# A change to a kernel

A Trainium2 kernel in raw Bass. Each change is traced through the code before it is run; then its result is given, and at the end why.

## The reference

~~~python
import numpy as np
import jax
import jax.numpy as jnp
def _softmax(x, axis=-1):
    return jax.nn.softmax(x, axis=axis)
def _gelu(x):
    return jax.nn.gelu(x, approximate=True)
def _silu(x):
    return jax.nn.silu(x)
def _sigmoid(x):
    return jax.nn.sigmoid(x)
def _layernorm(x, axis=-1, eps=1e-05):
    m = jnp.mean(x, axis=axis, keepdims=True)
    v = jnp.var(x, axis=axis, keepdims=True)
    return (x - m) / jnp.sqrt(v + eps)
def _scatter_add(tgt, idx, src, axis=0):
    return tgt.at[idx].add(src)
def _segment_sum(src, seg, n):
    return jax.ops.segment_sum(src, seg, n)
kernel_name = 'mk_cond_resid_d2_seqx_r8_14b6c7'
def setup_inputs(seed: int=0):
    np.random.seed(seed)
    _w = jnp.asarray
    def _rec_inputs():
        import jax
        import jax.numpy as jnp
        _rk = jax.random.key(seed)
        x = -0.000125 + 0.9999 * jax.random.normal(jax.random.fold_in(_rk, 1), (64, 32, 512), jnp.float32)
        _lenS = 32 - jax.random.randint(jax.random.fold_in(_rk, 7), (64,), 0, max(1, 32 // 4) + 1, jnp.int32)
        _lenS2 = 32 - jax.random.randint(jax.random.fold_in(_rk, 8), (64,), 0, max(1, 32 // 4) + 1, jnp.int32)
        itok_B_6_15 = jax.random.randint(jax.random.fold_in(_rk, 11), (64,), 6, 16, jnp.int32)
        itok_B_3_7 = jax.random.randint(jax.random.fold_in(_rk, 12), (64,), 3, 8, jnp.int32)
        return (x, itok_B_6_15, itok_B_3_7)
    x, itok_B_6_15, itok_B_3_7 = _rec_inputs()
    def _L0_cond_setup():
        import jax, jax.numpy as jnp
        import numpy as np
        B, S, D_IN, D_OUT = (4, 256, 512, 512)
        RANK, MAX_LORAS = (16, 32)
        key = jax.random.key(seed)
        ks = jax.random.split(key, 6)
        x = jax.random.normal(ks[0], (B, S, D_IN), dtype=jnp.float32)
        adapter_ids = jax.random.randint(ks[1], (B,), 0, MAX_LORAS)
        base_weight = jax.random.normal(ks[2], (D_OUT, D_IN), dtype=jnp.float32) * D_IN ** (-0.5)
        base_bias = jax.random.normal(ks[3], (D_OUT,), dtype=jnp.float32) * 0.01
        lora_A_w = jax.random.normal(ks[4], (MAX_LORAS, RANK, D_IN), dtype=jnp.float32) * D_IN ** (-0.5)
        lora_B_w = jax.random.normal(ks[5], (MAX_LORAS, D_OUT, RANK), dtype=jnp.float32) * RANK ** (-0.5)
        return {'x': x, 'adapter_ids': adapter_ids, 'base_weight': base_weight, 'base_bias': base_bias, 'lora_A_w': lora_A_w, 'lora_B_w': lora_B_w}
    _L0_cond_all = _L0_cond_setup()
    _L0_cond_in = {k: v for k, v in _L0_cond_all.items() if k in ('base_weight', 'base_bias', 'lora_A_w', 'lora_B_w')}
    del _L0_cond_all
    def _L1_cond_setup():
        import jax, jax.numpy as jnp
        import numpy as np
        RANK = 16
        ALPHA = 16.0
        SCALING = ALPHA / RANK
        N_ADAPTERS = 8
        IN_F = 512
        OUT_F = 512
        BATCH = 4
        SEQ = 256
        key = jax.random.key(seed)
        kx, ka, kb, ki = jax.random.split(key, 4)
        x = jax.random.normal(kx, (BATCH, SEQ, IN_F), dtype=jnp.float32)
        A = jax.random.normal(ka, (N_ADAPTERS, OUT_F, RANK), dtype=jnp.float32) * 0.02
        B = jax.random.normal(kb, (N_ADAPTERS, RANK, IN_F), dtype=jnp.float32) * 0.02
        adapter_ids = jax.random.randint(ki, (BATCH,), 0, N_ADAPTERS, dtype=jnp.int32)
        return {'x': x, 'A': A, 'B': B, 'adapter_ids': adapter_ids}
    _L1_cond_all = _L1_cond_setup()
    _L1_cond_in = {k: v for k, v in _L1_cond_all.items() if k in ('A', 'B')}
    del _L1_cond_all
    return {'x': x, 'itok_B_6_15': itok_B_6_15, 'itok_B_3_7': itok_B_3_7, 'L0_cond_base_weight': _L0_cond_in['base_weight'], 'L0_cond_base_bias': _L0_cond_in['base_bias'], 'L0_cond_lora_A_w': _L0_cond_in['lora_A_w'], 'L0_cond_lora_B_w': _L0_cond_in['lora_B_w'], 'L1_cond_A': _L1_cond_in['A'], 'L1_cond_B': _L1_cond_in['B']}
def reference(x, itok_B_6_15, itok_B_3_7, L0_cond_base_weight, L0_cond_base_bias, L0_cond_lora_A_w, L0_cond_lora_B_w, L1_cond_A, L1_cond_B):
    import jax
    import jax.numpy as jnp
    def _L0_cond_ref(x, adapter_ids, base_weight, base_bias, lora_A_w, lora_B_w):
        import jax, jax.numpy as jnp
        import numpy as np
        B, S, D_IN, D_OUT = (4, 256, 512, 512)
        RANK, MAX_LORAS = (16, 32)
        result = jnp.einsum('bsd,od->bso', x, base_weight) + base_bias
        A = lora_A_w[adapter_ids]
        Bw = lora_B_w[adapter_ids]
        h = jnp.einsum('bsd,brd->bsr', x, A)
        lora_out = jnp.einsum('bsr,bor->bso', h, Bw)
        result = result + lora_out
        return result.astype(x.dtype)
    def _L1_cond_ref(x, A, B, adapter_ids):
        import jax, jax.numpy as jnp
        import numpy as np
        RANK = 16
        ALPHA = 16.0
        SCALING = ALPHA / RANK
        N_ADAPTERS = 8
        IN_F = 512
        OUT_F = 512
        BATCH = 4
        SEQ = 256
        B_sel = B[adapter_ids]
        A_sel = A[adapter_ids]
        Bx = jnp.einsum('bni,bri->bnr', x, B_sel)
        out = jnp.einsum('bnr,bor->bno', Bx, A_sel)
        return out * SCALING
    x = x + _L0_cond_ref(x, itok_B_6_15, L0_cond_base_weight, L0_cond_base_bias, L0_cond_lora_A_w, L0_cond_lora_B_w)
    x = x + _L1_cond_ref(x, L1_cond_A, L1_cond_B, itok_B_3_7)
    return x
_drawn_inputs = setup_inputs
def setup_inputs(seed=0):
    import zlib
    import numpy as np
    out = dict(_drawn_inputs(seed))
    spreads = {}
    factors = {'L0_cond_base_bias': 8.0}
    for name, (base, spread) in spreads.items():
        noise = np.random.default_rng([zlib.crc32(name.encode()), seed]).standard_normal(out[name].shape)
        drawn = base * np.exp(spread * noise) if base else spread * noise
        out[name] = jnp.asarray(drawn.astype(out[name].dtype))
    for name, factor in factors.items():
        out[name] = (out[name] * factor).astype(out[name].dtype)
    return out
~~~

## The kernel

This version passes the check below. Parts that the changes do not touch are left out, as marked.

~~~python
from contextlib import ExitStack
import concourse.bass as bass
from concourse import mybir
F32 = mybir.dt.float32
F32R = mybir.dt.float32r
I32 = mybir.dt.int32
U32 = mybir.dt.uint32
ALU = mybir.AluOpType
ACT = mybir.ActivationFunctionType
P = 128
B, S, D = 64, 32, 512
R = 16
N0, N1 = 32, 8
C = D // P
NB = P // S
NBLK = B * S // P
SLOTS = 3
X_SLOTS = 3
WARM_UPS = 6
FILLERS = 2
L0, L1 = 0, 1
HI, LO = 0, 1
GROUPS = (N0 + N1) * R // P
G_COL, BB_COL = D, D + P
ROW = BB_COL + 4
X_GROUPS = ((0, 1), (1, 2), (2, 3), (3, 4), (4, 6), (6, 8), (8, 12), (12, 16))
GATHERS = 4
ROW_BLOCKS = 3
def two_lora_layers(nc, x, ids0, ids1, weight, bias, lora_a, lora_b, l1_a, l1_b, out):
# ... lines 30 to 33 left out
    with ctx:
        def sb(name, shape, dtype=F32):
            return ctx.enter_context(nc.sbuf_tensor(name, shape, dtype))
        def sem(name):
            return ctx.enter_context(nc.semaphore(name))
# ... lines 39 to 42 left out
        a_rows = sb("a_rows", [P, C, D])
# ... lines 44 to 55 left out
        b1_cols = sb("b1_cols", [P, C, P])
        bw_by_rank = sb("bw_by_rank", [P, R, P])
        a1_by_rank = sb("a1_by_rank", [P, R, P])
        row_ends = sb("row_ends", [P, GROUPS, ROW - D])
        ids_all_f = sb("ids_all_f", [P, 2, NBLK, NB])
        rank_mask = sb("rank_mask", [P, 2, NB])
        row_of_rank = sb("row_of_rank", [P, 2, NB], I32)
        row_of_rank_f = sb("row_of_rank_f", [P, 2, NB])
        row_terms = sb("row_terms", [P, NBLK, 2, NB])
        row_sums = sb("row_sums", [P, NBLK])
        rows = sb("rows", [P, NBLK], U32)
        bias_b1_terms = sb("bias_b1_terms", [P, D])
        gathered_rows = sb("gathered_rows", [P, GATHERS, ROW])
        xt = sb("xt", [P, X_SLOTS, C, 2, P], F32R)
        up_rows = sb("up_rows", [P, 2, 2, D], F32R)
        g_sel = sb("g_sel", [P, 2, NB, 2, R])
        u_own = sb("u_own", [P, P])
        u_sel = sb("u_sel", [P, 2, 2, P], F32R)
        warm = sb("warm", [P, P])
        y = sb("y", [P, SLOTS, D])
        psum = ctx.enter_context(nc.psum_tensor("psum", [P, 8, D], F32))
        banks = [psum[:, i, :] for i in range(8)]
        HALF = D // 2
        SLOT_BANK = (3, 5, 1)
        U, XT = banks[0], banks[7]
        u_blocks = U[:, P:2 * P]
        u_now = U[:, 0:P]
        W_LEFT, D_AT, U_AT = (0, P), (P + D, 0), ((1, HALF), (0, 0))
        def bank_of(k, half):
            return banks[SLOT_BANK[k % SLOTS] + half]
        def products(k):
            at, left = SLOT_BANK[k % SLOTS], W_LEFT[k % 2]
            return psum[:, at:at + 2, left:left + HALF]
        def u_of(k):
            half, left = U_AT[k % 2]
            return bank_of(k, half)[:, left:left + P]
        by_rank_dram = nc.dram_tensor("by_rank", (GROUPS * P, ROW), F32, kind="Internal").ap()
        ids_in, ids_all_in, a_in, bw_in = sem("ids_in"), sem("ids_all_in"), sem("a_in"), sem("bw_in")
        w_in = [sem(f"w_in_{oc}") for oc in range(C)]
        a1_in, b1_in, bias_in = sem("a1_in"), sem("b1_in"), sem("bias_in")
        table_stored = sem("table_stored")
        x_loaded = [sem(f"x_loaded_{g}") for g in range(len(X_GROUPS))]
        gathered = [sem(f"gathered_{s}") for s in range(GATHERS)]
        y_stored = [sem(f"y_stored_{s}") for s in range(SLOTS)]
        pool_step, zeros_ready = sem("pool_step"), sem("zeros_ready")
        ident_ready, masks_ready = sem("ident_ready"), sem("masks_ready")
        bw_by_rank_ready, a1_by_rank_ready = sem("bw_by_rank_ready"), sem("a1_by_rank_ready")
        rows_step, rows_ready, warm_ready = sem("rows_step"), sem("rows_ready"), sem("warm_ready")
        a1_zeroed = sem("a1_zeroed")
        filled, act_drained, dve_drained = sem("filled"), sem("act_drained"), sem("dve_drained")
        w_plus, ids_f_ready = sem("w_plus"), sem("ids_f_ready")
        w_chunked = [sem(f"w_chunked_{oc}") for oc in range(C)]
        bias_b1_step, bias_b1_ready = sem("bias_b1_step"), sem("bias_b1_ready")
        xt_filled, u_filled, gh_filled, out_filled = sem("xt_filled"), sem("u_filled"), sem("gh_filled"), sem("out_filled")
        xt_hi_ready, xt_lo_ready = sem("xt_hi_ready"), sem("xt_lo_ready")
        sel0_ready, sel1_ready = sem("sel0_ready"), sem("sel1_ready")
        up_hi_ready, up_ready = sem("up_hi_ready"), sem("up_ready")
        g_ready = sem("g_ready")
        u_blocks_ready, u_own_ready = sem("u_blocks_ready"), sem("u_own_ready")
        u_hi_ready, u_ready = sem("u_hi_ready"), sem("u_ready")
        y_ready = sem("y_ready")
        FILL_BANK = {"b1": 0, "w0": 1, "w1": 2, "w2": 5, "w3": 6, "c1": 4, "bw0": 0, "bw1": 1, "bw2": 2,
                     "bw3": 5, "g": 6, "a0": 1, "a1": 2, "a2": 5, "a3": 0}
        FILLS = list(FILL_BANK)
        ACT_DRAINS = ["w0", "w1", "w2", "w3", "c1", "g", "a0", "a1", "a2", "a3"]
        DVE_DRAINS = ["b1", "w0", "w1", "w2", "w3", "bw0", "bw1", "bw2", "bw3", "c1", "a0", "a1", "a2", "a3"]
        def fill_of(name):
            return banks[FILL_BANK[name]]
        def wait_filled(engine, name):
            engine.wait_ge(filled, FILLS.index(name) + 1)
        def wait_drained(engine, name):
            if name in ACT_DRAINS:
                engine.wait_ge(act_drained, ACT_DRAINS.index(name) + 1)
            if name in DVE_DRAINS:
                engine.wait_ge(dve_drained, DVE_DRAINS.index(name) + 1)
        def chunk(rows_of, c):
            return rows_of.rearrange("p (m c) -> p c m", c=C)[:, c, :]
        def x_group(k):
            return [g for g, (first, end) in enumerate(X_GROUPS) if first <= k < end][0]
        def store_by_rank(queue, by_rank_part, n, row, c):
            view = by_rank_dram[row:row + n * R, c * P:(c + 1) * P].rearrange("(n r) o -> n r o", r=R)
            step = P // n
            queue.dma_start(view, by_rank_part[bass.ds(c * step // C, n, step=step), :, :]).then_inc(table_stored, 16)
        block = ctx.enter_context(nc.Block())
        @block.sync
        def _(sp):
            def load_x(group):
                first, end = X_GROUPS[group]
                if first < ROW_BLOCKS:
                    sp.dma_start(x_rows[:, first, :], x_blocks[first, :, :]).then_inc(x_loaded[group], 16)
                    return
                for g in range(P // S):
                    sp.dma_start(x_squares[g * S:(g + 1) * S, first * NB:end * NB, :],
                                 x_squares_of[g, :, first * NB:end * NB, :]).then_inc(x_loaded[group], 16)
# ... lines 150 to 152 left out
                sp.dma_start(w_rows[:, oc, :], w_view[:, oc, :]).then_inc(w_in[oc], 16)
            load_x(0)
            sp.dma_start(bw_rows[:, :, :], lora_b.rearrange("n (c p) r -> (n c) p r", p=P)).then_inc(bw_in, 16)
            sp.dma_start(a_rows[:, :, :], lora_a.rearrange("(g n) r d -> (n r) g d", g=C)).then_inc(a_in, 16)
            load_x(1)
            sp.wait_ge(a1_zeroed, 1)
            sp.dma_start(a1_rows[bass.ds(0, N1 * C, step=P // (N1 * C)), :, :],
                         l1_a.rearrange("n (c p) r -> (n c) p r", p=P)).then_inc(a1_in, 16)
            load_x(2)
            for layer, ids_of in ((L0, ids0), (L1, ids1)):
                sp.dma_start(ids_all[:, layer, :, :].rearrange("p k b -> p (k b)"),
                             ids_of.rearrange("(a k) -> a k", a=1).to_broadcast([P, B])).then_inc(ids_all_in, 16)
            sp.dma_start(bias_all[:, :], bias.rearrange("(a n) -> a n", a=1).to_broadcast([P, D])).then_inc(bias_in, 16)
            sp.wait_ge(bw_by_rank_ready, 2)
            for c in range(C):
                store_by_rank(sp, bw_by_rank, N0, 0, c)
            sp.wait_ge(a1_by_rank_ready, 2)
            for c in range(C):
                store_by_rank(sp, a1_by_rank, N1, N0 * R, c)
            sp.wait_ge(zeros_ready, 2)
            sp.wait_ge(bias_b1_ready, 1)
            wait_drained(sp, "g")
            sp.dma_start(by_rank_dram.rearrange("(g p) c -> p g c", p=P)[:, :, D:ROW], row_ends[:, :, :]).then_inc(table_stored, 16)
            load_x(3)
            for k in range(NBLK - 1):
                if k in (0, 1, 3, 6):
                    load_x(4 + (0, 1, 3, 6).index(k))
                sp.wait_ge(y_ready, k + 1)
                sp.dma_start(out_blocks[k, :, :], y[:, k % SLOTS, :]).then_inc(y_stored[k % SLOTS], 16)
# ... lines 182 to 189 left out
        def adapters_of(engine, k, layer):
            _, values = nc.values_load_multi_w_load_instructions(
                ids[0:1, layer, k * NB:(k + 1) * NB], engines=[engine.engine], min_val=0,
                max_val=(N0, N1)[layer] - 1,
                skip_runtime_bounds_check_because="the inputs index the adapter tables")
            return values
        @block.gpsimd
        def _(pool):
# ... lines 198 to 217 left out
                nc.gpsimd.affine_select(out=g_sel[:, s, :, :, :], in_=g_sel[:, s, :, :, :],
                                        compare_op=ALU.not_equal, fill=1.0, base=0, pattern=[[-1, P]],
                                        channel_multiplier=1).then_inc(masks_ready, 1)
            nc.gpsimd.memset(row_ends[:, :, BB_COL - D:ROW - D], 0.0).then_inc(zeros_ready, 1)
            nc.gpsimd.tensor_copy(row_ends[:, GROUPS - 1, 0:P], ident[:, :]).then_inc(zeros_ready, 1)
            pool.wait_ge(w_plus, C)
            nc.gpsimd.tensor_copy(w_chunks[:, C - 1, :, :],
# ... lines 225 to 255 left out
                                    in1=row_terms[:, :, L0, 1:2], op=ALU.add).then_inc(rows_step, 1)
            pool.wait_ge(rows_step, 8)
            nc.gpsimd.tensor_copy(rows[:, :], row_sums[:, :]).then_inc(rows_ready, 1)
            def gather(k):
                if k >= GATHERS:
                    pool.wait_ge(up_ready, k - GATHERS + 1)
                    pool.wait_ge(g_ready, k - GATHERS + 1)
                    pool.wait_ge(u_own_ready, k - GATHERS + 1)
                nc.gpsimd.indirect_dma_start(out=gathered_rows[:, k % GATHERS, :], out_offset=None, in_=by_rank_dram[:, :],
                                             in_offset=bass.IndirectOffsetOnAxis(ap=rows[:, k:k + 1], axis=0),
                                             ).then_inc(gathered[k % GATHERS], 16)
            def g_select(k):
                n1 = adapters_of(pool, k, L1)
                pool.wait_ge(gathered[k % GATHERS], 16 * (k // GATHERS) + 16)
                if k >= 2:
                    pool.wait_ge(gh_filled, k - 1)
                for b in range(NB):
                    last = nc.gpsimd.tensor_tensor(
                        out=g_sel[:, k % 2, b, L1, :], in0=gathered_rows[:, k % GATHERS, bass.ds(n1[b] * R + G_COL, R)],
                        in1=batch_mask[:, b, 0:R], op=ALU.mult)
                last.then_inc(g_ready, 1)
            def up_low(k):
                pool.wait_ge(up_hi_ready, k + 1)
                nc.gpsimd.tensor_tensor(out=up_rows[:, k % 2, LO, :], in0=gathered_rows[:, k % GATHERS, 0:D],
                                        in1=up_rows[:, k % 2, HI, :], op=ALU.subtract).then_inc(up_ready, 1)
            pool.wait_ge(rows_ready, 1)
            pool.wait_ge(ids_in, 32)
            pool.wait_ge(masks_ready, 4)
            pool.wait_ge(table_stored, (2 * C + 1) * 16)
            gather(0)
            gather(1)
            gather(2)
            for k in range(NBLK):
                g_select(k)
                up_low(k)
                if k + 3 < NBLK:
                    gather(k + 3)
        HALVES = ((HI, HI), (HI, LO), (LO, HI))
        @block.tensor
        def _(pe):
            pe.wait_ge(warm_ready, 1)
            def keep_warm(n):
                for _ in range(n):
                    nc.tensor.matmul(XT[:, 0:P], warm[:, :], warm[:, :], start=True, stop=True)
            keep_warm(WARM_UPS)
            pe.wait_ge(ident_ready, 1)
            def w_fill(oc):
                pe.wait_ge(w_plus, oc + 1)
                for c in range(C):
                    last = nc.tensor.transpose(fill_of(f"w{oc}")[:, c * P:(c + 1) * P],
                                               chunk(w_rows[:, oc, :], c), ident[:, :])
                last.then_inc(filled, 1)
            def c1_part(oc):
                pe.wait_ge(w_chunked[oc], 1)
                for c in range(C):
                    last = nc.tensor.matmul(fill_of("c1")[:, c * P:(c + 1) * P], w_chunks[:, oc, c, :], b1_cols[:, oc, :],
                                            start=(oc == 0 and c == 0), stop=(oc == C - 1), skip_group_check=True)
                if oc == C - 1:
                    last.then_inc(filled, 1)
            def base(k, chunks, halves=range(2)):
                left = W_LEFT[k % 2]
                regions = [(left, left + HALF, P), (left, left + HALF, P + HALF)]
                at_half, at = U_AT[k % 2]
                start = min(at, left)
                regions[at_half] = (start, start + HALF + P, min(D_AT[k % 2], P + at_half * HALF))
                for c in chunks:
                    for n, (x_part, w_part) in enumerate(HALVES):
                        for half in halves:
                            start, end, col = regions[half]
                            last = nc.tensor.matmul(bank_of(k, half)[:, start:end], xt[:, k % X_SLOTS, c, x_part, :],
                                                    wd[:, w_part, c, col:col + end - start],
                                                    start=(c == 0 and n == 0), stop=(c == C - 1 and n == 2))
                if C - 1 in chunks and U_AT[k % 2][0] in halves:
                    last.then_inc(u_filled, 1)
            def x_fill(k):
                if k >= 1:
                    pe.wait_ge(xt_lo_ready, k)
                pe.wait_ge(x_loaded[x_group(k)], 16)
                for c in range(C):
                    last = nc.tensor.transpose(XT[:, c * P:(c + 1) * P], chunk(x_rows[:, k, :], c), ident[:, :])
                last.then_inc(xt_filled, 1)
            def wait_x(k):
                pe.wait_ge(xt_hi_ready, k + 1)
                pe.wait_ge(xt_lo_ready, k + 1)
            def wait_d(k):
                pe.wait_ge(sel0_ready, k + 1)
                pe.wait_ge(sel1_ready, k + 1)
            def wait_slot(k):
                if k >= SLOTS:
                    pe.wait_ge(y_ready, k - SLOTS + 1)
            def add_gh(k):
                pe.wait_ge(u_own_ready, k + 1)
                pe.wait_ge(g_ready, k + 1)
                nc.tensor.matmul(u_now, g_sel[:, k % 2, :, :, :], u_own[:, :],
                                 start=True, stop=True).then_inc(gh_filled, 1)
            def up(k, by_half=False):
                pe.wait_ge(up_ready, k + 1)
                pe.wait_ge(u_ready, k + 1)
                for half in range(2):
                    for u_part, r_part in HALVES:
                        last = nc.tensor.matmul(products(k)[:, half, :], u_sel[:, k % 2, u_part, :],
                                                up_rows[:, k % 2, r_part, half * HALF:(half + 1) * HALF],
                                                start=False, stop=True, skip_group_check=True)
                    if half == 1 or by_half:
                        last.then_inc(out_filled, 1)
            pe.wait_ge(b1_in, 16)
            for c in range(C):
                last = nc.tensor.transpose(fill_of("b1")[:, c * P:(c + 1) * P], b1_rows[:, c * P:(c + 1) * P],
                                           ident[:, :])
            last.then_inc(filled, 1)
            w_fill(0)
            keep_warm(FILLERS)
            wait_drained(pe, "b1")
            c1_part(0)
            w_fill(1)
# ... lines 371 to 384 left out
            wait_x(0)
            wait_drained(pe, "w1")
            base(0, range(C), halves=[0])
            wait_drained(pe, "w3")
            wait_drained(pe, "bw3")
            for g in range(4):
                for oc in range(C):
                    last = nc.tensor.matmul(fill_of("g")[:, g * P:(g + 1) * P], bw_cols[:, oc, g * P:(g + 1) * P],
                                            b1_cols[:, oc, :], start=(oc == 0), stop=(oc == C - 1))
            last.then_inc(filled, 1)
            x_fill(2)
            pe.wait_ge(a_in, 16)
            for g, earlier in enumerate(("bw1", "bw2", "bw3", "bw0")):
                wait_drained(pe, earlier)
# ... lines 399 to 413 left out
            base(1, range(C), halves=[0])
            add_gh(0)
            wait_d(2)
            base(2, [0, 1], halves=[1])
            up(0)
            base(2, [2, 3], halves=[1])
            add_gh(1)
            for k in range(3, NBLK - 1):
                wait_x(k)
# ... lines 423 to 444 left out
        def by_adapter(g):
            return fill_of(f"a{g}").rearrange("p (c n r) -> p n c r", c=C, r=R)
        def w_columns(part, oc):
            return wd[:, part, :, P + oc * P:P + (oc + 1) * P]
        def c1_by_adapter():
            return fill_of("c1").rearrange("p (c n r) -> p n c r", c=C, r=R)
        def chunked(bank):
            return bank.rearrange("p (c m) -> p c m", c=C)
        def selected(k, b, layer):
            col = D_AT[k % 2] + (b * 2 + layer) * R
            return wd[:, :, :, col:col + R]
        @block.scalar
        def _(act):
            def copy(dst, src):
                return nc.scalar.activation(dst, src, ACT.Copy)
            def xt_high(k):
                act.wait_ge(xt_filled, k + 1)
                if k >= X_SLOTS:
                    act.wait_ge(u_filled, k - X_SLOTS + 1)
                copy(xt[:, k % X_SLOTS, :, HI, :], chunked(XT)).then_inc(xt_hi_ready, 1)
            def select(k, layer, n=None):
                ready, table = ((sel0_ready, table0_rounded), (sel1_ready, table1_rounded))[layer]
                n = n or adapters_of(act, k, layer)
                if k >= 2:
                    act.wait_ge(u_filled, k - 1)
                for b in range(NB):
                    last = copy(selected(k, b, layer), table[:, bass.ds(n[b], 1), :, :, :])
                last.then_inc(ready, 1)
            def up_high(k):
                act.wait_ge(gathered[k % GATHERS], 16 * (k // GATHERS) + 16)
                if k >= 2:
                    act.wait_ge(out_filled, k - 1)
                copy(up_rows[:, k % 2, HI, :], gathered_rows[:, k % GATHERS, 0:D]).then_inc(up_hi_ready, 1)
            def u_high(k):
                act.wait_ge(gh_filled, k + 1)
                if k >= 2:
                    act.wait_ge(out_filled, k - 1)
                copy(u_sel[:, k % 2, HI, :], u_now).then_inc(u_hi_ready, 1)
            for layer, ids_of in ((L0, ids0), (L1, ids1)):
                act.dma_start(ids[0:1, layer, :], ids_of.rearrange("(a k) -> a k", a=1)).then_inc(ids_in, 16)
            def w_high(oc):
                wait_filled(act, f"w{oc}")
                copy(w_columns(HI, oc), chunked(fill_of(f"w{oc}"))).then_inc(act_drained, 1)
            act.wait_ge(ids_in, 32)
            first = {(k, layer): adapters_of(act, k, layer) for k in range(2) for layer in (L0, L1)}
            for oc in range(C):
                w_high(oc)
            xt_high(0)
            act.wait_ge(bw_in, 16)
# ... lines 494 to 496 left out
            xt_high(1)
            act.wait_ge(a1_in, 16)
            copy(a1_by_rank[:, 0:R // 2, :], a1_rows[:, :, 0:R // 2].rearrange("p o r -> p r o")).then_inc(a1_by_rank_ready, 1)
            wait_drained(act, "c1")
            select(0, L1, first[0, L1])
            select(1, L1, first[1, L1])
            wait_filled(act, "g")
            copy(row_ends[:, 0:N0 * R // P, 0:P], fill_of("g").rearrange("p (g m) -> p g m", m=P)).then_inc(act_drained, 1)
            xt_high(2)
            for g in range(4):
                wait_filled(act, f"a{g}")
                copy(table0_rounded[:, g * 8:g * 8 + 8, HI, :, :], by_adapter(g)).then_inc(act_drained, 1)
            wait_drained(act, "a3")
            select(0, L0, first[0, L0])
            select(1, L0, first[1, L0])
            select(2, L0)
            select(2, L1)
            up_high(0)
            xt_high(3)
            u_high(0)
            select(3, L0)
            up_high(1)
            select(3, L1)
            u_high(1)
# ... lines 521 to 531 left out
        def _(dve):
            def low(dst, whole, high):
                return nc.vector.tensor_tensor(out=dst, in0=whole, in1=high, op=ALU.subtract)
            def x_turn(k):
                group = x_group(k)
                if k >= 1:
                    dve.wait_ge(xt_lo_ready, k)
                dve.wait_ge(x_loaded[group], 16 * (P // S))
                nc.vector.transpose(out=XT.rearrange("p (c b s) -> p b c s", c=C, b=NB),
                                    in_=x_squares[:, k * NB:(k + 1) * NB, :].rearrange("p b (i c) -> p b c i", c=C),
                                    ).then_inc(xt_filled, 1)
            def xt_low(k):
                dve.wait_ge(xt_hi_ready, k + 1)
                low(xt[:, k % X_SLOTS, :, LO, :], chunked(XT), xt[:, k % X_SLOTS, :, HI, :]).then_inc(xt_lo_ready, 1)
            def turn_u(k):
                dve.wait_ge(u_filled, k + 1)
                if k >= 1:
                    dve.wait_ge(u_own_ready, k)
                nc.vector.transpose(out=u_blocks, in_=u_of(k)).then_inc(u_blocks_ready, 1)
            def own_u(k):
                dve.wait_ge(u_blocks_ready, k + 1)
                dve.wait_ge(gathered[k % GATHERS], 16 * (k // GATHERS) + 16)
                if k >= 1:
                    dve.wait_ge(gh_filled, k)
                nc.vector.scalar_tensor_tensor(out=u_own[:, :], in0=u_blocks,
                                               scalar=gathered_rows[:, k % GATHERS, BB_COL:BB_COL + 1],
                                               in1=batch_mask[:, :, :].rearrange("p b s -> p (b s)"),
                                               op0=ALU.add, op1=ALU.mult).then_inc(u_own_ready, 1)
            def u_low(k):
                dve.wait_ge(u_hi_ready, k + 1)
                low(u_sel[:, k % 2, LO, :], u_now, u_sel[:, k % 2, HI, :]).then_inc(u_ready, 1)
            def finish(k):
                dve.wait_ge(out_filled, k + 1)
                if k >= SLOTS:
                    dve.wait_ge(y_stored[k % SLOTS], 16 * (k // SLOTS))
                nc.vector.tensor_tensor(out=y[:, k % SLOTS, :].rearrange("p (h n) -> p h n", h=2), in0=products(k),
                                        in1=bias_all[:, :].rearrange("p (h n) -> p h n", h=2),
                                        op=ALU.add).then_inc(y_ready, 1)
# ... lines 570 to 572 left out
            def plus(oc):
                dve.wait_ge(w_in[oc], 16)
                diagonal = w_rows[:, oc, oc * P:(oc + 1) * P]
                nc.vector.tensor_tensor(out=diagonal, in0=diagonal, in1=ident[:, :], op=ALU.add).then_inc(w_plus, 1)
            def w_low(oc):
                dve.wait_ge(act_drained, ACT_DRAINS.index(f"w{oc}") + 1)
                low(w_columns(LO, oc), chunked(fill_of(f"w{oc}")), w_columns(HI, oc)).then_inc(dve_drained, 1)
            def lay_chunks(oc):
                dve.wait_ge(w_plus, oc + 1)
                nc.vector.tensor_copy(w_chunks[:, oc, :, :],
                                      w_rows[:, oc, :].rearrange("p (m c) -> p c m", c=C)).then_inc(w_chunked[oc], 1)
            plus(0)
            wait_filled(dve, "b1")
            nc.vector.tensor_copy(b1_cols[:, :, :], chunked(fill_of("b1"))).then_inc(dve_drained, 1)
            lay_chunks(0)
            plus(1)
            lay_chunks(1)
# ... lines 590 to 595 left out
            nc.vector.tensor_copy(bw_by_rank[:, R // 2:R, :],
                                  bw_rows[:, :, R // 2:R].rearrange("p o r -> p r o")).then_inc(bw_by_rank_ready, 1)
            xt_low(0)
            for q in range(4):
                wait_filled(dve, f"bw{q}")
                nc.vector.tensor_copy(bw_cols[:, :, :].rearrange("p c (n r) -> p c n r", r=R)[:, :, :, 4 * q:4 * q + 4],
                                      fill_of(f"bw{q}").rearrange("p (r n c) -> p c n r", n=N0, c=C)).then_inc(dve_drained, 1)
            dve.wait_ge(act_drained, ACT_DRAINS.index("c1") + 1)
            low(table1_rounded[:, :, LO, :, :], c1_by_adapter(), table1_rounded[:, :, HI, :, :]).then_inc(dve_drained, 1)
            xt_low(1)
            dve.wait_ge(ids_all_in, 32)
            nc.vector.tensor_scalar(out=ids_all_f[:, :, :, :], in0=ids_all[:, :, :, :], scalar1=float(R), scalar2=None,
                                    op0=ALU.mult).then_inc(ids_f_ready, 1)
            dve.wait_ge(bias_b1_step, 1)
            dve.wait_ge(zeros_ready, 2)
            nc.vector.reduce_sum(row_ends[:, GROUPS - 1, BB_COL - D:BB_COL - D + 1], bias_b1_terms[:, :],
                                 axis=mybir.AxisListType.X).then_inc(bias_b1_ready, 1)
            xt_low(2)
            for g in range(4):
                dve.wait_ge(act_drained, ACT_DRAINS.index(f"a{g}") + 1)
                low(table0_rounded[:, g * 8:g * 8 + 8, LO, :, :], by_adapter(g),
                    table0_rounded[:, g * 8:g * 8 + 8, HI, :, :]).then_inc(dve_drained, 1)
            dve.wait_ge(masks_ready, 2)
            dve.wait_ge(bias_in, 16)
            turn_u(0)
            x_turn(3)
            own_u(0)
            xt_low(3)
            u_low(0)
            turn_u(1)
            own_u(1)
            finish(0)
            u_low(1)
            for k in range(3, NBLK):
# ... lines 630 to 648 left out
_INPUTS = ["x", "itok_B_6_15", "itok_B_3_7", "L0_cond_base_weight", "L0_cond_base_bias",
           "L0_cond_lora_A_w", "L0_cond_lora_B_w", "L1_cond_A", "L1_cond_B"]
def kernel(**inputs):
# ... lines 652 to 656 left out
    for name in _INPUTS:
        a = np.ascontiguousarray(inputs[name])
        arrays[f"in_{name}"] = a
        args.append(nc.dram_tensor(f"in_{name}", a.shape, mybir.dt.from_np(a.dtype), kind="ExternalInput").ap())
    out = nc.dram_tensor("out", (B, S, D), F32, kind="ExternalOutput").ap()
# ... lines 662 to 664 left out
~~~

## The check

Each version is built for the chip and then run in the instruction-level simulator with its race detector on. The run must end, and the outputs must be finite and agree with the reference within bounds. A version can fail by a data race, a semaphore race, a deadlock, NaN or inf, wrong values, a read of memory that it has not written, or a refusal by the build. The simulator fills memory that was never written with NaN and refuses most reads of bytes that still belong to an earlier tile.

## Change 1, to the kernel above

~~~diff
--- before.py
+++ after.py
@@ -16,13 +16,15 @@
 NBLK = B * S // P
 SLOTS = 3
 X_SLOTS = 3
-WARM_UPS = 6
-FILLERS = 2
+WARM_UPS = 5
 L0, L1 = 0, 1
 HI, LO = 0, 1
 GROUPS = (N0 + N1) * R // P
-G_COL, BB_COL = D, D + P
-ROW = BB_COL + 4
+G_COL, BB_COL = 0, P
+ENDS = P + 4
+UNITS = 5
+ROW = UNITS * ENDS
+UP_AT = ROW - D
 X_GROUPS = ((0, 1), (1, 2), (2, 3), (3, 4), (4, 6), (6, 8), (8, 12), (12, 16))
 GATHERS = 4
 ROW_BLOCKS = 3
@@ -56,7 +58,7 @@
         b1_cols = sb("b1_cols", [P, C, P])
         bw_by_rank = sb("bw_by_rank", [P, R, P])
         a1_by_rank = sb("a1_by_rank", [P, R, P])
-        row_ends = sb("row_ends", [P, GROUPS, ROW - D])
+        row_ends = sb("row_ends", [P, GROUPS, UP_AT])
         ids_all_f = sb("ids_all_f", [P, 2, NBLK, NB])
         rank_mask = sb("rank_mask", [P, 2, NB])
         row_of_rank = sb("row_of_rank", [P, 2, NB], I32)
@@ -64,14 +66,17 @@
         row_terms = sb("row_terms", [P, NBLK, 2, NB])
         row_sums = sb("row_sums", [P, NBLK])
         rows = sb("rows", [P, NBLK], U32)
+        first_units = sb("first_units", [P, 1], U32)
         bias_b1_terms = sb("bias_b1_terms", [P, D])
         gathered_rows = sb("gathered_rows", [P, GATHERS, ROW])
+        first_ends = sb("first_ends", [P, ENDS])
         xt = sb("xt", [P, X_SLOTS, C, 2, P], F32R)
         up_rows = sb("up_rows", [P, 2, 2, D], F32R)
         g_sel = sb("g_sel", [P, 2, NB, 2, R])
         u_own = sb("u_own", [P, P])
         u_sel = sb("u_sel", [P, 2, 2, P], F32R)
         warm = sb("warm", [P, P])
+        table_call = sb("table_call", [P, 1])
         y = sb("y", [P, SLOTS, D])
         psum = ctx.enter_context(nc.psum_tensor("psum", [P, 8, D], F32))
         banks = [psum[:, i, :] for i in range(8)]
@@ -93,8 +98,9 @@
         ids_in, ids_all_in, a_in, bw_in = sem("ids_in"), sem("ids_all_in"), sem("a_in"), sem("bw_in")
         w_in = [sem(f"w_in_{oc}") for oc in range(C)]
         a1_in, b1_in, bias_in = sem("a1_in"), sem("b1_in"), sem("bias_in")
-        table_stored = sem("table_stored")
+        table_stored, ends_stored = sem("table_stored"), sem("ends_stored")
         x_loaded = [sem(f"x_loaded_{g}") for g in range(len(X_GROUPS))]
+        first_ends_gathered = sem("first_ends_gathered")
         gathered = [sem(f"gathered_{s}") for s in range(GATHERS)]
         y_stored = [sem(f"y_stored_{s}") for s in range(SLOTS)]
         pool_step, zeros_ready = sem("pool_step"), sem("zeros_ready")
@@ -110,6 +116,7 @@
         xt_hi_ready, xt_lo_ready = sem("xt_hi_ready"), sem("xt_lo_ready")
         sel0_ready, sel1_ready = sem("sel0_ready"), sem("sel1_ready")
         up_hi_ready, up_ready = sem("up_hi_ready"), sem("up_ready")
+        first_up_ready = sem("first_up_ready")
         g_ready = sem("g_ready")
         u_blocks_ready, u_own_ready = sem("u_blocks_ready"), sem("u_own_ready")
         u_hi_ready, u_ready = sem("u_hi_ready"), sem("u_ready")
@@ -117,8 +124,8 @@
         FILL_BANK = {"b1": 0, "w0": 1, "w1": 2, "w2": 5, "w3": 6, "c1": 4, "bw0": 0, "bw1": 1, "bw2": 2,
                      "bw3": 5, "g": 6, "a0": 1, "a1": 2, "a2": 5, "a3": 0}
         FILLS = list(FILL_BANK)
-        ACT_DRAINS = ["w0", "w1", "w2", "w3", "c1", "g", "a0", "a1", "a2", "a3"]
-        DVE_DRAINS = ["b1", "w0", "w1", "w2", "w3", "bw0", "bw1", "bw2", "bw3", "c1", "a0", "a1", "a2", "a3"]
+        ACT_DRAINS = ["b1", "w0", "w1", "w2", "w3", "c1", "g", "a0", "a1", "a2", "a3"]
+        DVE_DRAINS = ["w0", "w1", "w2", "w3", "bw0", "bw1", "bw2", "bw3", "c1", "a0", "a1", "a2", "a3"]
         def fill_of(name):
             return banks[FILL_BANK[name]]
         def wait_filled(engine, name):
@@ -128,12 +135,26 @@
                 engine.wait_ge(act_drained, ACT_DRAINS.index(name) + 1)
             if name in DVE_DRAINS:
                 engine.wait_ge(dve_drained, DVE_DRAINS.index(name) + 1)
+        def ends(k, col, width):
+            if k == 0:
+                return first_ends[:, bass.ds(col, width)]
+            return gathered_rows[:, k % GATHERS, bass.ds(col, width)]
+        def wait_ends(engine, k):
+            if k == 0:
+                engine.wait_ge(first_ends_gathered, 16)
+            else:
+                engine.wait_ge(gathered[k % GATHERS], 16 * (k // GATHERS) + 16)
+        def wait_up_rows(engine, k):
+            if k == 0:
+                engine.wait_ge(first_up_ready, 1)
+            else:
+                engine.wait_ge(up_ready, k)
         def chunk(rows_of, c):
             return rows_of.rearrange("p (m c) -> p c m", c=C)[:, c, :]
         def x_group(k):
             return [g for g, (first, end) in enumerate(X_GROUPS) if first <= k < end][0]
         def store_by_rank(queue, by_rank_part, n, row, c):
-            view = by_rank_dram[row:row + n * R, c * P:(c + 1) * P].rearrange("(n r) o -> n r o", r=R)
+            view = by_rank_dram[row:row + n * R, UP_AT + c * P:UP_AT + (c + 1) * P].rearrange("(n r) o -> n r o", r=R)
             step = P // n
             queue.dma_start(view, by_rank_part[bass.ds(c * step // C, n, step=step), :, :]).then_inc(table_stored, 16)
         block = ctx.enter_context(nc.Block())
@@ -153,28 +174,30 @@
                 sp.dma_start(w_rows[:, oc, :], w_view[:, oc, :]).then_inc(w_in[oc], 16)
             load_x(0)
             sp.dma_start(bw_rows[:, :, :], lora_b.rearrange("n (c p) r -> (n c) p r", p=P)).then_inc(bw_in, 16)
-            sp.dma_start(a_rows[:, :, :], lora_a.rearrange("(g n) r d -> (n r) g d", g=C)).then_inc(a_in, 16)
             load_x(1)
+            load_x(2)
             sp.wait_ge(a1_zeroed, 1)
             sp.dma_start(a1_rows[bass.ds(0, N1 * C, step=P // (N1 * C)), :, :],
                          l1_a.rearrange("n (c p) r -> (n c) p r", p=P)).then_inc(a1_in, 16)
-            load_x(2)
             for layer, ids_of in ((L0, ids0), (L1, ids1)):
                 sp.dma_start(ids_all[:, layer, :, :].rearrange("p k b -> p (k b)"),
                              ids_of.rearrange("(a k) -> a k", a=1).to_broadcast([P, B])).then_inc(ids_all_in, 16)
             sp.dma_start(bias_all[:, :], bias.rearrange("(a n) -> a n", a=1).to_broadcast([P, D])).then_inc(bias_in, 16)
+            sp.dma_start(a_rows[:, :, :], lora_a.rearrange("(g n) r d -> (n r) g d", g=C)).then_inc(a_in, 16)
             sp.wait_ge(bw_by_rank_ready, 2)
             for c in range(C):
                 store_by_rank(sp, bw_by_rank, N0, 0, c)
+            sp.wait_ge(zeros_ready, 2)
+            sp.wait_ge(bias_b1_ready, 1)
+            wait_drained(sp, "g")
+            sp.dma_start(by_rank_dram.rearrange("(g p) c -> p g c", p=P)[:, :, 0:UP_AT], row_ends[:, :, :]).then_inc(ends_stored, 16)
             sp.wait_ge(a1_by_rank_ready, 2)
             for c in range(C):
                 store_by_rank(sp, a1_by_rank, N1, N0 * R, c)
-            sp.wait_ge(zeros_ready, 2)
-            sp.wait_ge(bias_b1_ready, 1)
-            wait_drained(sp, "g")
-            sp.dma_start(by_rank_dram.rearrange("(g p) c -> p g c", p=P)[:, :, D:ROW], row_ends[:, :, :]).then_inc(table_stored, 16)
             load_x(3)
             for k in range(NBLK - 1):
+                if k == 0:
+                    sp.wait_ge(gathered[0], 16)
                 if k in (0, 1, 3, 6):
                     load_x(4 + (0, 1, 3, 6).index(k))
                 sp.wait_ge(y_ready, k + 1)
@@ -218,7 +241,7 @@
                 nc.gpsimd.affine_select(out=g_sel[:, s, :, :, :], in_=g_sel[:, s, :, :, :],
                                         compare_op=ALU.not_equal, fill=1.0, base=0, pattern=[[-1, P]],
                                         channel_multiplier=1).then_inc(masks_ready, 1)
-            nc.gpsimd.memset(row_ends[:, :, BB_COL - D:ROW - D], 0.0).then_inc(zeros_ready, 1)
+            nc.gpsimd.memset(row_ends[:, :, BB_COL:UP_AT], 0.0).then_inc(zeros_ready, 1)
             nc.gpsimd.tensor_copy(row_ends[:, GROUPS - 1, 0:P], ident[:, :]).then_inc(zeros_ready, 1)
             pool.wait_ge(w_plus, C)
             nc.gpsimd.tensor_copy(w_chunks[:, C - 1, :, :],
@@ -256,9 +279,11 @@
                                     in1=row_terms[:, :, L0, 1:2], op=ALU.add).then_inc(rows_step, 1)
             pool.wait_ge(rows_step, 8)
             nc.gpsimd.tensor_copy(rows[:, :], row_sums[:, :]).then_inc(rows_ready, 1)
+            nc.gpsimd.tensor_scalar(out=first_units[:, :], in0=row_sums[:, 0:1], scalar1=float(UNITS), scalar2=None,
+                                    op0=ALU.mult).then_inc(rows_ready, 1)
             def gather(k):
                 if k >= GATHERS:
-                    pool.wait_ge(up_ready, k - GATHERS + 1)
+                    wait_up_rows(pool, k - GATHERS)
                     pool.wait_ge(g_ready, k - GATHERS + 1)
                     pool.wait_ge(u_own_ready, k - GATHERS + 1)
                 nc.gpsimd.indirect_dma_start(out=gathered_rows[:, k % GATHERS, :], out_offset=None, in_=by_rank_dram[:, :],
@@ -266,26 +291,33 @@
                                              ).then_inc(gathered[k % GATHERS], 16)
             def g_select(k):
                 n1 = adapters_of(pool, k, L1)
-                pool.wait_ge(gathered[k % GATHERS], 16 * (k // GATHERS) + 16)
+                wait_ends(pool, k)
                 if k >= 2:
                     pool.wait_ge(gh_filled, k - 1)
                 for b in range(NB):
                     last = nc.gpsimd.tensor_tensor(
-                        out=g_sel[:, k % 2, b, L1, :], in0=gathered_rows[:, k % GATHERS, bass.ds(n1[b] * R + G_COL, R)],
+                        out=g_sel[:, k % 2, b, L1, :], in0=ends(k, n1[b] * R + G_COL, R),
                         in1=batch_mask[:, b, 0:R], op=ALU.mult)
                 last.then_inc(g_ready, 1)
             def up_low(k):
                 pool.wait_ge(up_hi_ready, k + 1)
-                nc.gpsimd.tensor_tensor(out=up_rows[:, k % 2, LO, :], in0=gathered_rows[:, k % GATHERS, 0:D],
+                nc.gpsimd.tensor_tensor(out=up_rows[:, k % 2, LO, :], in0=gathered_rows[:, k % GATHERS, UP_AT:ROW],
                                         in1=up_rows[:, k % 2, HI, :], op=ALU.subtract).then_inc(up_ready, 1)
-            pool.wait_ge(rows_ready, 1)
+            pool.wait_ge(rows_ready, 2)
             pool.wait_ge(ids_in, 32)
             pool.wait_ge(masks_ready, 4)
-            pool.wait_ge(table_stored, (2 * C + 1) * 16)
+            pool.wait_ge(ends_stored, 16)
+            nc.gpsimd.indirect_dma_start(out=first_ends[:, :], out_offset=None,
+                                         in_=by_rank_dram.rearrange("n (u c) -> (n u) c", c=ENDS),
+                                         in_offset=bass.IndirectOffsetOnAxis(ap=first_units[:, 0:1], axis=0),
+                                         ).then_inc(first_ends_gathered, 16)
+            pool.wait_ge(table_stored, 2 * C * 16)
             gather(0)
             gather(1)
+            g_select(0)
             gather(2)
-            for k in range(NBLK):
+            gather(3)
+            for k in range(1, NBLK):
                 g_select(k)
                 up_low(k)
                 if k + 3 < NBLK:
@@ -349,7 +381,7 @@
                 nc.tensor.matmul(u_now, g_sel[:, k % 2, :, :, :], u_own[:, :],
                                  start=True, stop=True).then_inc(gh_filled, 1)
             def up(k, by_half=False):
-                pe.wait_ge(up_ready, k + 1)
+                wait_up_rows(pe, k)
                 pe.wait_ge(u_ready, k + 1)
                 for half in range(2):
                     for u_part, r_part in HALVES:
@@ -364,7 +396,6 @@
                                            ident[:, :])
             last.then_inc(filled, 1)
             w_fill(0)
-            keep_warm(FILLERS)
             wait_drained(pe, "b1")
             c1_part(0)
             w_fill(1)
@@ -385,6 +416,7 @@
             wait_x(0)
             wait_drained(pe, "w1")
             base(0, range(C), halves=[0])
+            x_fill(2)
             wait_drained(pe, "w3")
             wait_drained(pe, "bw3")
             for g in range(4):
@@ -392,7 +424,6 @@
                     last = nc.tensor.matmul(fill_of("g")[:, g * P:(g + 1) * P], bw_cols[:, oc, g * P:(g + 1) * P],
                                             b1_cols[:, oc, :], start=(oc == 0), stop=(oc == C - 1))
             last.then_inc(filled, 1)
-            x_fill(2)
             pe.wait_ge(a_in, 16)
             for g, earlier in enumerate(("bw1", "bw2", "bw3", "bw0")):
                 wait_drained(pe, earlier)
@@ -414,9 +445,9 @@
             base(1, range(C), halves=[0])
             add_gh(0)
             wait_d(2)
-            base(2, [0, 1], halves=[1])
+            base(2, range(0, C - 1), halves=[1])
             up(0)
-            base(2, [2, 3], halves=[1])
+            base(2, [C - 1], halves=[1])
             add_gh(1)
             for k in range(3, NBLK - 1):
                 wait_x(k)
@@ -474,7 +505,7 @@
                 act.wait_ge(gathered[k % GATHERS], 16 * (k // GATHERS) + 16)
                 if k >= 2:
                     act.wait_ge(out_filled, k - 1)
-                copy(up_rows[:, k % 2, HI, :], gathered_rows[:, k % GATHERS, 0:D]).then_inc(up_hi_ready, 1)
+                copy(up_rows[:, k % 2, HI, :], gathered_rows[:, k % GATHERS, UP_AT:ROW]).then_inc(up_hi_ready, 1)
             def u_high(k):
                 act.wait_ge(gh_filled, k + 1)
                 if k >= 2:
@@ -485,9 +516,14 @@
             def w_high(oc):
                 wait_filled(act, f"w{oc}")
                 copy(w_columns(HI, oc), chunked(fill_of(f"w{oc}"))).then_inc(act_drained, 1)
+            act.wait_ge(warm_ready, 1)
+            copy(table_call[:, :], warm[:, 0:1])
+            wait_filled(act, "b1")
+            copy(b1_cols[:, :, :], chunked(fill_of("b1"))).then_inc(act_drained, 1)
+            w_high(0)
             act.wait_ge(ids_in, 32)
             first = {(k, layer): adapters_of(act, k, layer) for k in range(2) for layer in (L0, L1)}
-            for oc in range(C):
+            for oc in range(1, C):
                 w_high(oc)
             xt_high(0)
             act.wait_ge(bw_in, 16)
@@ -497,12 +533,12 @@
             xt_high(1)
             act.wait_ge(a1_in, 16)
             copy(a1_by_rank[:, 0:R // 2, :], a1_rows[:, :, 0:R // 2].rearrange("p o r -> p r o")).then_inc(a1_by_rank_ready, 1)
+            xt_high(2)
             wait_drained(act, "c1")
             select(0, L1, first[0, L1])
             select(1, L1, first[1, L1])
             wait_filled(act, "g")
             copy(row_ends[:, 0:N0 * R // P, 0:P], fill_of("g").rearrange("p (g m) -> p g m", m=P)).then_inc(act_drained, 1)
-            xt_high(2)
             for g in range(4):
                 wait_filled(act, f"a{g}")
                 copy(table0_rounded[:, g * 8:g * 8 + 8, HI, :, :], by_adapter(g)).then_inc(act_drained, 1)
@@ -511,9 +547,9 @@
             select(1, L0, first[1, L0])
             select(2, L0)
             select(2, L1)
-            up_high(0)
             xt_high(3)
             u_high(0)
+            up_high(0)
             select(3, L0)
             up_high(1)
             select(3, L1)
@@ -550,11 +586,11 @@
                 nc.vector.transpose(out=u_blocks, in_=u_of(k)).then_inc(u_blocks_ready, 1)
             def own_u(k):
                 dve.wait_ge(u_blocks_ready, k + 1)
-                dve.wait_ge(gathered[k % GATHERS], 16 * (k // GATHERS) + 16)
+                wait_ends(dve, k)
                 if k >= 1:
                     dve.wait_ge(gh_filled, k)
                 nc.vector.scalar_tensor_tensor(out=u_own[:, :], in0=u_blocks,
-                                               scalar=gathered_rows[:, k % GATHERS, BB_COL:BB_COL + 1],
+                                               scalar=ends(k, BB_COL, 1),
                                                in1=batch_mask[:, :, :].rearrange("p b s -> p (b s)"),
                                                op0=ALU.add, op1=ALU.mult).then_inc(u_own_ready, 1)
             def u_low(k):
@@ -582,8 +618,6 @@
                 nc.vector.tensor_copy(w_chunks[:, oc, :, :],
                                       w_rows[:, oc, :].rearrange("p (m c) -> p c m", c=C)).then_inc(w_chunked[oc], 1)
             plus(0)
-            wait_filled(dve, "b1")
-            nc.vector.tensor_copy(b1_cols[:, :, :], chunked(fill_of("b1"))).then_inc(dve_drained, 1)
             lay_chunks(0)
             plus(1)
             lay_chunks(1)
@@ -596,21 +630,24 @@
             nc.vector.tensor_copy(bw_by_rank[:, R // 2:R, :],
                                   bw_rows[:, :, R // 2:R].rearrange("p o r -> p r o")).then_inc(bw_by_rank_ready, 1)
             xt_low(0)
-            for q in range(4):
+            def lay_bw(q):
                 wait_filled(dve, f"bw{q}")
                 nc.vector.tensor_copy(bw_cols[:, :, :].rearrange("p c (n r) -> p c n r", r=R)[:, :, :, 4 * q:4 * q + 4],
                                       fill_of(f"bw{q}").rearrange("p (r n c) -> p c n r", n=N0, c=C)).then_inc(dve_drained, 1)
+            for q in range(3):
+                lay_bw(q)
+            xt_low(1)
+            lay_bw(3)
             dve.wait_ge(act_drained, ACT_DRAINS.index("c1") + 1)
             low(table1_rounded[:, :, LO, :, :], c1_by_adapter(), table1_rounded[:, :, HI, :, :]).then_inc(dve_drained, 1)
-            xt_low(1)
             dve.wait_ge(ids_all_in, 32)
             nc.vector.tensor_scalar(out=ids_all_f[:, :, :, :], in0=ids_all[:, :, :, :], scalar1=float(R), scalar2=None,
                                     op0=ALU.mult).then_inc(ids_f_ready, 1)
+            xt_low(2)
             dve.wait_ge(bias_b1_step, 1)
             dve.wait_ge(zeros_ready, 2)
-            nc.vector.reduce_sum(row_ends[:, GROUPS - 1, BB_COL - D:BB_COL - D + 1], bias_b1_terms[:, :],
+            nc.vector.reduce_sum(row_ends[:, GROUPS - 1, BB_COL:BB_COL + 1], bias_b1_terms[:, :],
                                  axis=mybir.AxisListType.X).then_inc(bias_b1_ready, 1)
-            xt_low(2)
             for g in range(4):
                 dve.wait_ge(act_drained, ACT_DRAINS.index(f"a{g}") + 1)
                 low(table0_rounded[:, g * 8:g * 8 + 8, LO, :, :], by_adapter(g),
@@ -618,11 +655,13 @@
             dve.wait_ge(masks_ready, 2)
             dve.wait_ge(bias_in, 16)
             turn_u(0)
+            own_u(0)
             x_turn(3)
-            own_u(0)
             xt_low(3)
             u_low(0)
             turn_u(1)
+            dve.wait_ge(up_hi_ready, 1)
+            low(up_rows[:, 0, LO, :], gathered_rows[:, 0, UP_AT:ROW], up_rows[:, 0, HI, :]).then_inc(first_up_ready, 1)
             own_u(1)
             finish(0)
             u_low(1)
~~~

### Trace

1. Hunks in order.
- Constants: `FILLERS` removed, `WARM_UPS` 5. `G_COL`=0, `BB_COL`=128, `ENDS`=132, `ROW`=660, `UP_AT`=148.
- Buffers: `row_ends` becomes [P,5,148]. `first_units`, `first_ends` and `table_call` are new.
- Semaphores `ends_stored`, `first_ends_gathered` and `first_up_ready` are new. "b1" moves from `DVE_DRAINS` to `ACT_DRAINS`.
- Helpers `ends`, `wait_ends` and `wait_up_rows` are new; `store_by_rank` is shifted by `UP_AT`.
- sync: `a_rows` load later, ends store before the a1 stores, wait on `gathered[0]` at k=0.
- gpsimd: `first_units`, an early gather of the ends, `g_select(0)` outside the loop, `up_low(0)` gone.
- tensor: fillers gone, `x_fill(2)` earlier, `base(2)` split 3+1.
- scalar: table call, b1 copy, `xt_high(2)` earlier, `up_high(0)` after `u_high(0)`.
- vector: b1 copy gone, `xt_low(1)`/`xt_low(2)` and `own_u(0)` moved, low part of `up_rows` slot 0 added.

2. Is every column of the new DRAM row written? Column block c goes to 148+128c, so c=3 ends at 660 = `ROW`. The ends store writes 0:148 for all five groups. In `row_ends`, groups 0-3 take 0:128 from "g", group 4 takes `ident`, and 128:148 is zeroed. The bias sum writes column 128 of group 4 after `dve.wait_ge(zeros_ready, 2)`. All 660 columns have a writer, and readers use `UP_AT:ROW`, 512 wide.

3. Does the early gather address the right bytes? The view "(n u) c" with c=132 puts unit 5r at element 660r, the start of row r. `first_units` is `row_sums[:, 0:1]` times 5, at most 639*5=3195, exact in fp32. `rows_ready` rises twice and is awaited at 2. The gather takes columns 0:132, inside 0:148, after `pool.wait_ge(ends_stored, 16)`; one DMA increments that semaphore.

4. Does that gather race with the by-rank stores still in flight? Those write columns 148 and up; the gather reads 0:132. The bytes are disjoint. Its `in_` argument does name the whole tensor, so a checker taking the full view as the footprint would see a conflict; nothing printed says it does, and the indexed bytes do not meet. It remains a residual risk.

5. Full gathers: `pool.wait_ge(table_stored, 2 * C * 16)` is 128, exactly eight stores of 16. Ends were already awaited. No part of that threshold can be met early, since all 128 increments are needed; this agrees with the Trainium skill's DMA page, where only the full count means that all data landed.

6. Slot reuse of `gathered_rows`. Gathers 0 to 3 fill slots 0 to 3. In the loop k=1 issues gather(4), which waits for `first_up_ready` 1, `g_ready` 1 and `u_own_ready` 1. The slot 0 readers are `up_high(0)` and the vector `low`; the latter waits for `up_hi_ready` 1, so `first_up_ready` covers both. gather(5) waits for `up_ready` 1, given by `up_low(1)`; a middle case, gather(9), waits for `up_ready` 5 from `up_low(5)`. The last, gather(15) at k=12, waits for 11. The shift by one is consistent.

7. `up_rows` slot 0: vector writes LO for k=0, and `up(0)` waits for `first_up_ready`. `up_low(2)` rewrites it after `up_hi_ready` 3, which follows `out_filled` 1 in `up_high(2)`. For k=15 `up` waits for `up_ready` 15, and fifteen `up_low` calls supply it.

8. `first_ends` readers: `g_select(0)` and `own_u(0)` both use `wait_ends` on 16. Highest dynamic column is 7*16+16=128, within 132. It is never rewritten.

9. Can the sync wait on `gathered[0]` mix two increments? gather(4) is issued only after `up_high(0)` passed 16, so the first sixteen are complete by then. The wait is met by gather(0) alone. All stores that gather(0) needs are issued earlier on sync, so no cycle arises.

10. Drain counts. ACT: b1=1, w0=2, through w3=5, c1=6, g=7. Printed waits use `.index`, and the scalar stream drains b1 then `w_high(0)`. Vector loses its first count along with the list entry. PE waits for b1 in `act_drained` before `c1_part(0)`, covering `b1_cols` and bank 0. The c1 copy and the bw fills are partly left out: kernel; the list order puts the fills ahead of "g".

11. `x_fill(2)` before "g": it needs `xt_lo_ready` 2. Vector reaches `xt_low(1)` after `lay_bw(2)`, with `lay_bw(3)` behind it; it needs `xt_high(1)`, which on scalar comes before any wait on "g". PE then waits for bw3, which follows. Scalar's `xt_high(2)` needs only `x_fill(2)`, and its later c1 wait needs vector's `lay_bw(3)` and c1 `low`, neither needing `xt_high(2)`. Vector's `xt_low(2)` comes after those. No cycle.

12. Start of steady work: `own_u(0)` needs the ends gather, whose chain is "g", `bias_b1_ready` and zeros, all ahead of it on vector. Then `x_turn(3)` → `xt_high(3)`, `add_gh(0)` → `u_high(0)` → `u_low(0)`. `turn_u(1)` needs `u_filled` 2 from `base(1, range(C), halves=[0])`, issued before `add_gh(0)`. The new `low` needs `up_high(0)`, now directly after `u_high(0)`. `up(0)` follows, then `base(2, [C - 1])`, `add_gh(1)`. `select(3, L0)` needs only `u_filled` 2. Pool's `up_low(1)` needs `up_high(1)`, also reachable.

13. PSUM bank 0 collisions: `add_gh(0)` starts after `own_u(0)`; `u_high(0)` follows `gh_filled`; `u_low(0)` follows `u_hi_ready`; `turn_u(1)` is behind it on vector, and `add_gh(1)` waits for `u_own_ready` 2. `up(0)` writes banks 3 and 4, while `turn_u(1)` reads bank 5 and `base(2)` uses bank 2. Bank 7 handovers keep their `xt_lo_ready` waits.

14. Legality: the new pool operations touch SBUF only; the scalar copy of b1 reads PSUM and writes fp32 SBUF. `table_call` reads `warm` after `warm_ready` and nobody reads its result. SBUF grows by roughly 1.1 KiB per partition, and the total cannot be formed. A left-out use of `FILLERS` cannot be judged (partly left out: kernel).

15. The suspicions closed, except step 4's footprint question and what step 14 could not judge. The riskiest new access is the early ends gather beside running stores; `pool.wait_ge(ends_stored, 16)` with the column split at `UP_AT` closes it. The forecast is a pass, with the footprint question as the main doubt.

Verdict before the run: it passes the check (chance of passing: 77 in 100).

### Result

The version passed the check. It also gave the right result on a Trainium2 chip.

## Why change 1 passed

A near version produced NaN or inf:

~~~text
NonfiniteError: by_rank has 2048 nan elements, 2.4242424242424243% of the runs that the gather moves
~~~

From that version to this one:

~~~diff
--- before.py
+++ after.py
@@ -25,4 +25,5 @@
 UNITS = 5
 ROW = UNITS * ENDS
+UP_AT = ROW - D
 X_GROUPS = ((0, 1), (1, 2), (2, 3), (3, 4), (4, 6), (6, 8), (8, 12), (12, 16))
 GATHERS = 4
@@ -58,5 +59,5 @@
         bw_by_rank = sb("bw_by_rank", [P, R, P])
         a1_by_rank = sb("a1_by_rank", [P, R, P])
-        row_ends = sb("row_ends", [P, GROUPS, ENDS])
+        row_ends = sb("row_ends", [P, GROUPS, UP_AT])
         ids_all_f = sb("ids_all_f", [P, 2, NBLK, NB])
         rank_mask = sb("rank_mask", [P, 2, NB])
@@ -154,5 +155,5 @@
             return [g for g, (first, end) in enumerate(X_GROUPS) if first <= k < end][0]
         def store_by_rank(queue, by_rank_part, n, row, c):
-            view = by_rank_dram[row:row + n * R, ENDS + c * P:ENDS + (c + 1) * P].rearrange("(n r) o -> n r o", r=R)
+            view = by_rank_dram[row:row + n * R, UP_AT + c * P:UP_AT + (c + 1) * P].rearrange("(n r) o -> n r o", r=R)
             step = P // n
             queue.dma_start(view, by_rank_part[bass.ds(c * step // C, n, step=step), :, :]).then_inc(table_stored, 16)
@@ -190,5 +191,5 @@
             sp.wait_ge(bias_b1_ready, 1)
             wait_drained(sp, "g")
-            sp.dma_start(by_rank_dram.rearrange("(g p) c -> p g c", p=P)[:, :, 0:ENDS], row_ends[:, :, :]).then_inc(ends_stored, 16)
+            sp.dma_start(by_rank_dram.rearrange("(g p) c -> p g c", p=P)[:, :, 0:UP_AT], row_ends[:, :, :]).then_inc(ends_stored, 16)
             sp.wait_ge(a1_by_rank_ready, 2)
             for c in range(C):
@@ -241,5 +242,5 @@
                                         compare_op=ALU.not_equal, fill=1.0, base=0, pattern=[[-1, P]],
                                         channel_multiplier=1).then_inc(masks_ready, 1)
-            nc.gpsimd.memset(row_ends[:, :, BB_COL:ENDS], 0.0).then_inc(zeros_ready, 1)
+            nc.gpsimd.memset(row_ends[:, :, BB_COL:UP_AT], 0.0).then_inc(zeros_ready, 1)
             nc.gpsimd.tensor_copy(row_ends[:, GROUPS - 1, 0:P], ident[:, :]).then_inc(zeros_ready, 1)
             pool.wait_ge(w_plus, C)
@@ -301,5 +302,5 @@
             def up_low(k):
                 pool.wait_ge(up_hi_ready, k + 1)
-                nc.gpsimd.tensor_tensor(out=up_rows[:, k % 2, LO, :], in0=gathered_rows[:, k % GATHERS, ENDS:ENDS + D],
+                nc.gpsimd.tensor_tensor(out=up_rows[:, k % 2, LO, :], in0=gathered_rows[:, k % GATHERS, UP_AT:ROW],
                                         in1=up_rows[:, k % 2, HI, :], op=ALU.subtract).then_inc(up_ready, 1)
             pool.wait_ge(rows_ready, 2)
@@ -505,5 +506,5 @@
                 if k >= 2:
                     act.wait_ge(out_filled, k - 1)
-                copy(up_rows[:, k % 2, HI, :], gathered_rows[:, k % GATHERS, ENDS:ENDS + D]).then_inc(up_hi_ready, 1)
+                copy(up_rows[:, k % 2, HI, :], gathered_rows[:, k % GATHERS, UP_AT:ROW]).then_inc(up_hi_ready, 1)
             def u_high(k):
                 act.wait_ge(gh_filled, k + 1)
@@ -661,5 +662,5 @@
             turn_u(1)
             dve.wait_ge(up_hi_ready, 1)
-            low(up_rows[:, 0, LO, :], gathered_rows[:, 0, ENDS:ENDS + D], up_rows[:, 0, HI, :]).then_inc(first_up_ready, 1)
+            low(up_rows[:, 0, LO, :], gathered_rows[:, 0, UP_AT:ROW], up_rows[:, 0, HI, :]).then_inc(first_up_ready, 1)
             own_u(1)
             finish(0)
~~~

The easiest place to break is the padding of the DRAM row. The early gather needs a row made of whole units, since it views `by_rank_dram` as "(n u) c" with `c=ENDS`. So `ROW = UNITS * ENDS` is 660, while the useful content is 132 + 512 = 644 columns. Sixteen columns have no natural writer.

`UP_AT = ROW - D` makes the front part 148 wide. `memset(row_ends[:, :, BB_COL:UP_AT], 0.0)` zeroes the pad, the ends store writes `0:UP_AT`, and `store_by_rank` fills 148 to 660.

In the near version the stores covered 0:132 and 132:644, so 644:660 was never written, yet a full gather moves the whole 660-wide row. The message matches exactly: 16 × 128 gathered rows = 2048 elements, and 16/660 = 2.4242…%. The deciding rule, from the check's text and the message, is that unwritten memory holds NaN and that what a gather moves must be finite. The near version's printed readers stop at `ENDS + D` = 644, so its values on a chip would likely be unharmed (not run).

The early gather reads 0:132, all stored before `pool.wait_ge(ends_stored, 16)` passes, and the a1 and bw stores touch only columns from 148 on.

The trace in hindsight. Step 2 decided it: it found a writer for all 660 columns, the exact property the near version lacks.

Step 12 is false in "all ahead of it on vector": the "g" copy runs on scalar and the `zeros_ready` increments on gpsimd. Vector only waits, for `zeros_ready` 2 and, through "a0" (`act_drained` 8), past "g" at 7.

Step 14 is false in "the new pool operations touch SBUF only": the new indirect DMA reads `by_rank_dram`.

The result settles step 4's footprint doubt and step 14's doubt over a left-out use of `FILLERS`. Steps 10 and 11 rested partly on left-out c1 and bw lines. Step 15 ranked the early gather riskiest, without naming the pad.

To carry over. When a DRAM row is padded so that a gather can view it in equal units, add up the column ranges of all stores against the full row width that each gather moves, including columns no compute reads.
